# A change to a kernel

A Trainium2 kernel in Tile for eight cores. Each change is traced through the code before it is run; then its result is given, and at the end why.

## The inputs

From the reference program:

~~~python
kernel_name = 'mk_metaformer_d1_conv_nchw384_r2_16ce35'
~~~

The reference program's inputs, by name, type and shape, before any split over the cores:

~~~text
x: bfloat16 [16, 192, 32, 32]
L0_conv_temperature: bfloat16 [8, 1, 1]
L0_conv_qkv_w: bfloat16 [576, 192]
L0_conv_qkv_b: bfloat16 [576]
L0_conv_proj_w: bfloat16 [192, 192]
L0_conv_proj_b: bfloat16 [192]
L0_ffn_gate_w: bfloat16 [192, 4]
L0_ffn_gate_b: bfloat16 [4]
L0_ffn_w1: bfloat16 [4, 192, 768]
L0_ffn_b1: bfloat16 [4, 768]
L0_ffn_w2: bfloat16 [4, 768, 192]
L0_ffn_b2: bfloat16 [4, 192]
~~~

## The kernel

This version passes the check below. Parts that the changes do not touch are left out, as marked.

~~~python
import math
from concourse import bass, mybir
from concourse.masks import make_identity
BF = mybir.dt.bfloat16
F32 = mybir.dt.float32
I32 = mybir.dt.int32
ACT = mybir.ActivationFunctionType
OP = mybir.AluOpType
AX = mybir.AxisListType
ET = mybir.EngineType
def input_shard_spec():
    return {"x": (("core_a", "core_b", "hbm"), None, None, None)}
def kernel(tc, ins, outs):
# ... lines 14 to 18 left out
    PE, DVE, SC, POOL, SP = nc.tensor, nc.vector, nc.scalar, nc.gpsimd, nc.sync
    with (
        tc.sbuf_pool(name="const", bufs=1) as cp,
        tc.sbuf_pool(name="work", bufs=2) as wk,
        tc.sbuf_pool(name="small", bufs=4) as sm,
        tc.sbuf_pool(name="probs", bufs=6) as pp,
        tc.psum_pool(name="ps_s", bufs=3) as ps_s,
        tc.psum_pool(name="ps_o", bufs=1) as ps_o,
        tc.psum_pool(name="ps_m", bufs=1) as ps_m,
        tc.manual_schedule(engines={ET.PE, ET.Activation, ET.DVE, ET.Pool}),
    ):
# ... lines 30 to 59 left out
        wTp = cp.tile([96, 2, 2, 4, 32], BF, name="wTp")
        blk = cp.tile([128, 128], BF, name="blk")
        ones = cp.tile([96, 96], BF, name="ones")
        eps6 = cp.tile([96, 1], F32, name="eps6")
        make_identity(nc, ident[:])
        DVE.memset(ones[:], 1.0)
        DVE.memset(eps6[:], 1e-6)
        DVE.memset(wTp[:], 0.0)
        POOL.memset(blk[:], 0.0)
        for h in range(4):
# ... lines 70 to 76 stand in the diff
            return ps_m.tile(shape, dt, name=name, tag="m")
        def rsqrt(dst, src, shape, tag):
            y0 = sm.tile(shape, F32, name="y0", tag=tag + "y0", bufs=1)
            a = sm.tile(shape, F32, name="ra", tag=tag + "ra", bufs=1)
            y1 = sm.tile(shape, F32, name="y1", tag=tag + "y1", bufs=1)
            def guess():
                DVE.tensor_scalar(y0[:].bitcast(I32), src.bitcast(I32), -0.5, float(0x5F3759DF), OP.mult, OP.add)
            def it(cur, nxt):
                DVE.scalar_tensor_tensor(a[:], cur, -0.5, cur, OP.mult, OP.mult)
                DVE.tensor_tensor(a[:], a[:], src, OP.mult)
                DVE.scalar_tensor_tensor(nxt, a[:], 1.5, cur, OP.add, OP.mult)
            return [lambda: (guess(), it(y0[:], y1[:])), lambda: it(y1[:], dst)]
# ... lines 89 to 91 left out
        for i in range(8):
            PE.matmul(wps[:], warm[:, 0:128], warm[:], start=i == 0, stop=i == 7)
        def busy(n):
            for _ in range(n):
                PE.matmul(wps[:], warm[:, 0:128], warm[:], start=True, stop=True)
        wsum = sm.tile([96, 6], F32, name="wsum", bufs=1)
        wmean = sm.tile([96, 6], F32, name="wmean", bufs=1)
        wc = cp.tile([96, 6, 192], BF, name="wc")
        wT = cp.tile([96, 2, 576], BF, name="wT")
        def centre(ts, t0, n):
            DVE.tensor_reduce(wsum[:, t0 : t0 + n], wq[:, t0 : t0 + n, :], AX.X, OP.add)
            DVE.tensor_scalar(wmean[:, t0 : t0 + n], wsum[:, t0 : t0 + n], 1.0 / 192, None, OP.mult)
# ... lines 104 to 107 left out
        for cc in range(2):
            for i, t in enumerate((0, 2)):
                PE.transpose(psA[:, cc, i, :], wc[:, t, cc * 96 : (cc + 1) * 96], ident[0:96, 0:96])
# ... lines 111 to 119 left out
        for hf in range(2):
            sl = slice(hf * 512, hf * 512 + 512)
            s = ps_s.tile([96, 2, 512], F32, name="lnps", tag="s")
            for i, src in enumerate((xs[0], xsq)):
                for cc in range(2):
                    PE.matmul(s[:, i, :], ones[:], src[:, cc, sl], start=cc == 0, stop=cc == 1)
            st0.append(s)
        busy(10)
        m2 = [wk.tile([96, 512], F32, name="m2", tag="uqb") for _ in range(2)]
        var = [wk.tile([96, 512], F32, name="var", tag="urn") for _ in range(2)]
        rstd0 = [wk.tile([96, 512], BF, name="rstd0", tag="osb") for _ in range(2)]
# ... lines 131 to 156 left out
        flag = nc.values_load(
            tflagi[0:1, 0:1],
            engines=[ET.PE, ET.DVE],
            min_val=0,
            max_val=1,
            skip_runtime_bounds_check_because="the value is a comparison's 0 or 1",
# ... lines 163 to 165 left out
        sls = [slice(hf * 512, hf * 512 + 512) for hf in range(2)]
# ... lines 167 to 180 left out
        def unit_a(w, hf):
            sl = slice(hf * 512, hf * 512 + 512)
            s = ps_s.tile([128, 2, 512], F32, name="un", tag="s")
            for cc in range(2):
                PE.matmul(
                    s[:, 0, :],
                    wTp[:, cc, w, :, :].rearrange("p h d -> p (h d)"),
                    xn[:, cc, sl],
# ... lines 189 to 199 left out
        def unit_b(w, hf, u):
            s, sq, qb = u
            sl = slice(hf * 512, hf * 512 + 512)
            PE.matmul(s[:, 1, :], blk[:], sq[:], start=True, stop=True)
            rn = wk.tile([128, 512], F32, name="urn", tag="urn")
            SC.activation(rn[:], s[:, 1, :], ACT.Abs_reciprocal_sqrt)
            DVE.scalar_tensor_tensor(qkT[0][:, 2 * w, sl], rn[:], 1e12, qb[:], OP.min, OP.mult)
        def wt_prep(ts, dst):
            ps = ps_m.tile([96, 2, 2, 96], BF, name="wps", tag="m")
            for cc in range(2):
                for i, t in enumerate(ts):
                    PE.transpose(ps[:, cc, i, :], wc[:, t, cc * 96 : (cc + 1) * 96], ident[0:96, 0:96])
# ... lines 212 to 230 left out
        for b in range(2):
            POOL.memset(va[b][:, :, :, 24:32], 0.0)
            POOL.memset(va[b][:, :, :, 24:25], 1.0)
        qkn = cp.tile([128, 8, 4, 4, 32], BF, name="qkn")
        POOL.memset(qkn[:, :, :, :, 24:32], 0.0)
        POOL.memset(qkn[:, :, 2:4, :, 24:25], 1.0)
        sel4 = cp.tile([128, 4], BF, name="sel4")
        POOL.tensor_copy(sel4[:].unsqueeze(2), id24)
# ... lines 239 to 242 left out
        b1v = ins[f + "b1"].rearrange("e (j u q) -> u e j q", u=2, q=128)
# ... lines 244 to 255 left out
        POOL.memset(pb[:], 0.0)
        SP.dma_start(out=pb[24:25, :], in_=ins[p + "proj_b"][:].unsqueeze(0))
        bv = cp.tile([128, 2, 128], BF, name="bv")
        POOL.memset(bv[:], 0.0)
# ... lines 260 to 268 left out
        POOL.memset(gwb[:], 0.0)
        SP.dma_start(out=gwa[:], in_=ins[f + "gate_w"][0:128, :])
        SP.dma_start(out=gwb[0:63, :], in_=ins[f + "gate_w"][128:191, :])
        SP.dma_start(out=gwr[:], in_=ins[f + "gate_w"][191:192, :].broadcast_to([128, 4]))
        w2 = cp.tile([128, 4, 6, 192], BF, name="w2")
        for e in range(4):
            SP.dma_start(out=w2[:, e, :, :], in_=ins[f + "w2"][e].rearrange("(k p) c -> p k c", p=128))
        b2b = cp.tile([16, 4, 192], BF, name="b2b")
        POOL.memset(b2b[:], 0.0)
        for t in range(4):
            SP.dma_start(out=b2b[4 * t : 4 * t + 4, t, :], in_=ins[f + "b2"][:, :])
        aT = [cp.tile([128, 2, 512], BF, name=f"aT{k}") for k in range(2)]
# ... lines 281 to 287 stand in the diff
        pw = cp.tile([128, 2, 192], BF, name="pw")
        gws = {}
        def prep_wt(ts, g):
            def go():
                for t in ts:
                    if t % 2:
                        DVE.tensor_scalar(wc[:, t, :], wq[:, t, :], wmean[:, t : t + 1], None, OP.subtract)
                ps = mis([96, 2, 2, 96], BF, "wps")
                for cc in range(2):
                    for i, t in enumerate(ts):
                        PE.transpose(ps[:, cc, i, :], wc[:, t, cc * 96 : (cc + 1) * 96], ident[0:96, 0:96])
                for cc in range(2):
                    dst = wT[:, cc, 0:384].rearrange("p (w g o) -> p w g o", w=2, g=2)[:, :, g, :]
                    DVE.tensor_copy(dst, ps[:, cc, :, :])
            return go
        def prep_offsets():
            for t in range(8):
                POOL.tensor_copy(qkn[:, t, 0:2, :, 24], tneg[:].rearrange("p (g h) -> p g h", g=2))
        def prep_proj():
            wpp = cp.tile([96, 2, 8, 32], BF, name="wpp")
            POOL.memset(wpp[:], 0.0)
            DVE.tensor_copy(wpp[:, :, :, 0:24], wp[:].rearrange("p t (h d) -> p t h d", d=24))
            ps = mis([128, 2, 192], BF, "wps")
            for g in range(2):
                for t in range(2):
                    PE.transpose(
# ... lines 314 to 318 left out
        def prep_bias():
            ps = mis([128, 192], F32, "wps")
            for g in range(2):
                PE.matmul(ps[:], bv[:, g, :], pw[:, g, :], start=g == 0, stop=g == 1)
            t = sm.tile([128, 192], F32, name="pbt", bufs=1)
            DVE.tensor_tensor(t[:], ps[:], pb[:], OP.add)
            DVE.tensor_tensor(pw[:, 0, :], pw[:, 0, :], t[:], OP.add)
        def prep_w1(e, u, i, eng):
            wr = wrow[:, e, :].rearrange("p (j u q) -> p u j q", u=2, q=128)
            sl = slice(64 * u, 64 * u + (63 if i == 2 else 64))
            eng.tensor_tensor(w1x[sl, i, e, :, :], w1x[sl, i, e, :, :], wr[sl, u, :, :], OP.subtract)
        def prep_gates():
            ga = sm.tile([128, 4], F32, name="ga", bufs=1)
# ... lines 332 to 336 left out
            gb = sm.tile([64, 4], F32, name="gb", bufs=1)
# ... lines 338 to 348 left out
            gws["a"], gws["al"], gws["b"] = hi, lo, bb
        class Qk:
            def __init__(self, b):
                self.b = b
                self.qk = cp.tile([128, 8, 4, 96], BF, name=f"qk{b}", tag="qk")
# ... lines 354 to 356 left out
                self.red = []
            def square(self):
                self.x2 = cp.tile([96, 2, 1024], BF, name=f"xsq{self.b}", tag="hT1")
                for h in range(2):
                    sl = slice(h * 512, (h + 1) * 512)
                    POOL.tensor_tensor(self.x2[:, :, sl], xs[1][:, :, sl], xs[1][:, :, sl], OP.mult)
            def stats(self):
                ps = mis([128, 8, 4], F32, "stps")
                for t in range(8):
                    sl = slice(t * 128, (t + 1) * 128)
                    for cc in range(2):
                        PE.matmul(ps[:, t, 0:2], xs[1][:, cc, sl], ones[:, 0:2], start=cc == 0, stop=cc == 1)
                    for cc in range(2):
                        PE.matmul(ps[:, t, 2:4], self.x2[:, cc, sl], ones[:, 0:2], start=cc == 0, stop=cc == 1)
                self.st = sm.tile([128, 8, 4], F32, name="stsb", bufs=1)
                DVE.tensor_copy(self.st[:], ps[:])
            def stats_items(self):
                v2 = sm.tile([128, 8], F32, name="v2")
                def go():
                    mu = sm.tile([128, 8], F32, name="mu")
                    DVE.tensor_scalar(mu[:], self.st[:, :, 0], 1.0 / 192, None, OP.mult)
                    mu2 = sm.tile([128, 8], F32, name="mu2")
                    DVE.tensor_tensor(mu2[:], mu[:], mu[:], OP.mult)
                    vr = sm.tile([128, 8], F32, name="vr")
                    DVE.scalar_tensor_tensor(vr[:], self.st[:, :, 2], 1.0 / 192, mu2[:], OP.mult, OP.subtract)
                    DVE.tensor_scalar(v2[:], vr[:], 0.0, 1e-6, OP.max, OP.add)
                return [go] + rsqrt(self.rstd[:], v2[:], [128, 8], "st")
            def part(self, ts, runs, gs):
                src = xn if self.b == 0 else xs[1]
                n, nt = len(range(4)[gs]), len(ts)
                ps = mis([128, nt, n, 96], F32, "qkps")
                for j, t in enumerate(ts):
                    sl = slice(t * 128, (t + 1) * 128)
                    i = 0
                    for g0, ng in runs:
                        for cc in range(2):
                            PE.matmul(
                                ps[:, j, i : i + ng, :],
                                src[:, cc, sl],
# ... lines 396 to 399 left out
                        i += ng
                bias = qkvb[:].rearrange("p (g c) -> p g c", g=4)[:, gs, :]
                for j, t in enumerate(ts):
                    dst = self.qk[:, t, gs, :]
                    if self.b == 0:
                        DVE.tensor_tensor(dst, ps[:, j, :, :], bias, OP.add)
                    else:
                        DVE.scalar_tensor_tensor(
                            dst, ps[:, j, :, :], self.rstd[:, t : t + 1], bias, OP.mult, OP.add
                        )
# ... lines 410 to 428 stand in the diff
                        if g < 2:
                            tb = tempf[:, 4 * g : 4 * g + 4].unsqueeze(1).broadcast_to([128, 4, 4])
# ... lines 431 to 437 stand in the diff
                        qkn[:, t, g, :, 0:24],
                        self.qk[:, t, g, :].rearrange("p (h d) -> p h d", d=24),
                        self.rn[:, g, t, :].unsqueeze(2).broadcast_to([128, 4, 24]),
                        OP.mult,
                    )
            def trans(self, j, gs):
                n = len(range(4)[gs])
                ps = mis([128, n, 512], BF, "tps")
                for i, g in enumerate(range(4)[gs]):
                    for t in range(4):
                        PE.transpose(
                            ps[:, i, t * 128 : (t + 1) * 128],
                            qkn[:, j * 4 + t, g, :, :].rearrange("p h d -> p (h d)"),
                            ident[:],
                        )
                DVE.tensor_copy(qkT[self.b][:, gs, j * 512 : (j + 1) * 512], ps[:])
            def v(self, ts):
                src = xn if self.b == 0 else xs[1]
                ps = mis([128, len(ts), 192], F32, "vps")
                for j, t in enumerate(ts):
                    sl = slice(t * 128, (t + 1) * 128)
                    for cc in range(2):
                        PE.matmul(ps[:, j, :], src[:, cc, sl], wT[:, cc, 384:576], start=cc == 0, stop=cc == 1)
                if self.b == 0:
                    DVE.tensor_copy(
                        va[0][:, ts[0] : ts[-1] + 1, :, 0:24], ps[:].rearrange("p t (h d) -> p t h d", d=24)
                    )
                    return
                for j, t in enumerate(ts):
                    i = ps[:, j, :].rearrange("p (h d) -> p h d", d=24)
# ... lines 468 to 486 stand in the diff
            with tc.If(flag != 0):
                for g in gs:
                    for hh in range(4):
                        h = 4 * g + hh
                        r = slice(32 * hh, 32 * hh + 24)
                        for nt in nts:
                            ps = ps_s.tile([128, 2, 512], F32, name="mps", tag="s")
                            for m in range(2):
                                PE.matmul(
# ... lines 496 to 502 left out
                            DVE.tensor_scalar(mxb[:, h, nt : nt + 1], mx[:, h, nt : nt + 1], -1.0, None, OP.mult)
                for g in gs:
                    for nt in nts:
                        sl = slice(nt * 128, (nt + 1) * 128)
                        em = wk.tile([128, 4, 32], BF, name="emx", tag="usq")
                        DVE.memset(em[:], 0.0)
                        DVE.tensor_copy(em[:, :, 24], mxb[:, 4 * g : 4 * g + 4, nt])
                        ps = ps_s.tile([128, 128], F32, name="eps", tag="s")
                        PE.matmul(ps[:], em[:].rearrange("p h d -> p (h d)"), ident[:], start=True, stop=True)
# ... lines 512 to 558 stand in the diff
            w = 4 // blk[2]
            for u in range(w):
                for h in range(4):
                    PE.matmul(
                        o[32 * h : 32 * h + 32, 0:n],
                        va[b][:, mt + u, g * 4 + h, :],
                        pts[h // 2][:, h % 2, u * n : u * n + n],
                        start=mt + u == 0,
                        stop=mt + u == 7,
                        skip_group_check=True,
                    )
            if mt + w == 8:
                osb = wk.tile([128, 512], BF, name="osb", tag="osb")
                DVE.tensor_copy(osb[:, 0:n], o[:, 0:n])
                done(osb)
        def flush(n=1):
            while pend and n:
                pv(*pend.pop(0))
                n -= 1
        def quad(b, blk, g, mt, st):
            s_, t0, nt = blk
            q0 = (s_ % 2) * 512 + t0 * 128
            n = nt * 128
            tiles = []
            for hp in range(2):
                s = ps_s.tile([128, 2, 512], F32, name="s", tag="s")
                keep(s[:, 0, :])
                for j in range(2):
                    r = slice(32 * (2 * hp + j), 32 * (2 * hp + j) + 25)
                    for u in range(4 // nt):
                        PE.matmul(
                            s[:, j, u * n : u * n + n],
                            qkT[b][r, 2 + g, (mt + u) * 128 : (mt + u + 1) * 128],
                            qkT[b][r, g, q0 : q0 + n],
                            start=True,
                            stop=True,
                            skip_group_check=True,
                        )
                tiles.append(s)
            pts = []
            for hp in range(2):
# ... lines 600 to 617 stand in the diff
            cell = {}
            def den():
                ps = mis([128, 4 * nt], F32, "dnps")
                for nt_ in range(nt):
                    PE.matmul(
                        ps[:, nt_ * 4 : nt_ * 4 + 4],
                        osb[:, nt_ * 128 : (nt_ + 1) * 128],
                        sel4[:],
                        start=True,
                        stop=True,
                    )
# ... lines 629 to 635 stand in the diff
                ps = mis([128, n], F32, "bcps")
                for t in range(nt):
                    PE.matmul(
                        ps[:, t * 128 : (t + 1) * 128],
                        cell["r"][:, t * 4 : t * 4 + 4, :].rearrange("p h d -> p (h d)"),
                        ident[:],
                        start=True,
                        stop=True,
                    )
                DVE.tensor_tensor(aT[s_ % 2][:, g, c0 : c0 + n], osb[:, 0:n], ps[:], OP.mult)
            return [(100, 1, den), (128 * nt, 1, mul)]
        def proj_items(blk):
            s_, t0, nt = blk
            b, nh = s_ // 2, s_ % 2
            id_ = f"{s_}{t0}"
            mv = cp.tile([128, nt, 2], F32, name=f"mv{id_}", tag=f"mv{nt}")
            rs = cp.tile([128, nt], F32, name=f"rsn{id_}", tag=f"rsn{nt}")
            a, y, xr = aT[s_ % 2], yt, x1[s_]
            def proj(t):
                ps = mis([128, 2, 192], F32, "pps")
                for j in range(2):
                    c0 = (t0 + t + j) * 128
                    sl = slice(c0, c0 + 128)
                    xl = slice(nh * 512 + c0, nh * 512 + c0 + 128)
                    for g in range(2):
                        PE.matmul(
                            ps[:, j, :], a[:, g, sl], pw[:, g, :], start=g == 0, stop=False, skip_group_check=True
                        )
                    for cc in range(2):
                        PE.matmul(
# ... lines 666 to 672 left out
                DVE.tensor_copy(xr[:, t0 + t : t0 + t + 2, :], ps[:])
                for j in range(2):
                    st = sm.tile([128, 6], F32, name="st")
                    DVE.bn_stats(st[:], ps[:, j, :])
                    DVE.bn_aggr(mv[:, t + j, :], st[:])
            ve = sm.tile([128, nt], F32, name="ve", tag=f"ve{nt}")
            def var_eps():
                DVE.tensor_scalar(ve[:], mv[:, :, 1], 1e-5, None, OP.add)
            def norm(t):
                for c0, d0, n in ((0, 0, 128), (128, 256, 63)):
                    DVE.tensor_scalar(
                        y[:, t0 + t, d0 : d0 + n],
                        xr[:, t0 + t, c0 : c0 + n],
                        mv[:, t, 0:1],
                        rs[:, t : t + 1],
# ... lines 688 to 690 left out
            def dup(t):
                t2 = slice(t0 + t, t0 + t + 2)
                POOL.tensor_copy(y[:, t2, 128:192], y[:, t2, 64:128])
                POOL.tensor_copy(y[:, t2, 192:256], y[:, t2, 0:64])
                POOL.tensor_copy(y[:, t2, 320:383], y[:, t2, 256:319])
            def tr(c0, n):
                ps = mis([128, n, nt * 128], BF, "trps")
                for cc in range(n):
                    for t in range(nt):
                        PE.transpose(
                            ps[:, cc, t * 128 : (t + 1) * 128],
# ... lines 702 to 708 stand in the diff
            for t in range(nt):
                its.append((0, 0, lambda t=t: norm(t)))
                if t % 2:
                    its.append((0, 0, lambda t=t: dup(t - 1)))
            if nt == 4:
                its += [(1000, 1, lambda: tr(0, 2)), (500, 0, lambda: tr(2, 1))]
            else:
                its += [(750, 1, lambda: tr(0, 3))]
            return its
        def gate_items(blk):
            s_, t0, nt = blk
            cell = {}
            gk = gat[s_]
            b3 = [128, nt, 4]
            def tmp(shape, name):
                return sm.tile(shape, F32, name=name, tag=f"{name}{nt}", bufs=2)
            def gates():
# ... lines 726 to 734 stand in the diff
                gs = cell["s"]
                m1 = tmp([128, nt], "m1")
                DVE.tensor_reduce(m1[:], gs[:], AX.X, OP.max)
                sc = cell["c"] = tmp(b3, "sc")
                DVE.tensor_tensor(sc[:], gs[:], m1[:].unsqueeze(2).broadcast_to(b3), OP.subtract)
                ex = tmp(b3, "ex")
                POOL.tensor_tensor(
                    ex[:].rearrange("p t e -> p (t e)"),
                    econ[:, 0 : 4 * nt],
# ... lines 744 to 765 left out
            def g2b():
# ... lines 767 to 773 left out
                DVE.tensor_tensor(
                    gk[:, t0 : t0 + nt, :], em[:], rd[:].unsqueeze(2).broadcast_to(b3), OP.mult
                )
            def g3():
                gb = sm.tile([128, 4 * nt], BF, name="gb", tag=f"gb{nt}", bufs=2)
                DVE.tensor_copy(gb[:], gk[:, t0 : t0 + nt, :].rearrange("p t e -> p (t e)"))
                ps = mis([4 * nt, 128], BF, "gtps")
                PE.transpose(ps[:], gb[:], ident[:])
                gT = cell["t"] = cp.tile([16, 128], BF, name=f"gT{s_}{t0}", tag="gT")
                DVE.tensor_copy(gT[0 : 4 * nt, :], ps[:])
            def g4(h):
                ps = mis([128, 2, 192], F32, "gbps")
                for j in range(2):
                    PE.matmul(
                        ps[:, j, :],
                        cell["t"][0 : 4 * nt, :],
                        b2b[0 : 4 * nt, 2 * h + j, :],
                        start=True,
                        stop=True,
                    )
# ... lines 794 to 800 stand in the diff
            s_, t0, nt = blk
            n, c0 = nt * 128, t0 * 128
            if c == 0 and t0 == 0:
                hT[s_] = cp.tile([128, 24, 512], BF, name=f"hT_{s_}", tag=f"hT{s_ % 2}")
            s = ps_s.tile([128, 2, 512], F32, name="s", tag="s")
            w = 4 // nt
            for u in range(w):
                e, jp = (c * w + u) // 3, (c * w + u) % 3
                for i in range(3):
                    for j, r in enumerate((slice(0, 64), slice(64, 128))):
# ... lines 811 to 817 stand in the diff
            dst = hT[s_][:, 2 * w * c : 2 * w * c + 2 * w, c0 : c0 + n]
            SC.activation(
                dst.rearrange("p (u j) q -> p j u q", j=2), s[:].rearrange("p j (u q) -> p j u q", u=w), ACT.Gelu
            )
        ots = {}
        def ffn2(blk, t, es):
            s_ = blk[0]
            if s_ not in ots:
                ots[s_] = cp.tile([128, 4, 192], BF, name=f"ot{s_}", tag="ot", bufs=2)
            ps = mis([128, len(es), 192], F32, "f2ps")
            sl = slice(t * 128, (t + 1) * 128)
            for i, e in enumerate(es):
                for q in range(6):
                    PE.matmul(ps[:, i, :], hT[s_][:, e * 6 + q, sl], w2[:, e, q, :], start=q == 0, stop=q == 5)
            for i, e in enumerate(es):
                dst = ots[s_][:, t, :] if e == 3 else x1[s_][:, t, :]
                DVE.scalar_tensor_tensor(
                    dst, ps[:, i, :], gat[s_][:, t, e : e + 1], x1[s_][:, t, :], OP.mult, OP.add
                )
        def fin(s_, t0, n):
            ps = mis([96, 2, n * 128], BF, "trps")
            for t in range(n):
                for cc in range(2):
                    PE.transpose(
                        ps[:, cc, t * 128 : (t + 1) * 128], ots[s_][:, t0 + t, cc * 96 : (cc + 1) * 96], ident[:]
                    )
            send(s_, ps, t0 * 128, n * 128)
        def ffn2_items(blk):
            s_, t0, nt = blk
            items = []
            for t in range(t0, t0 + nt):
                items += [(1150, 0, lambda t=t, e=e: ffn2(blk, t, (e, e + 1))) for e in (0, 2)]
                if t % 2:
                    items.append((500, 1, lambda t=t: fin(s_, t - 1, 2)))
            return items
        ov = out.rearrange("(r b) (c p) h w -> b p r c (h w)", b=2, p=96)
        def send(k, ps, c0, n):
            b, nh = k // 2, k % 2
            i = state["sent"] = state["sent"] + 1
            mine = cp.tile([96, 2, n], BF, name=f"mine{i}", tag=f"mine{i % 2}")
            every = cp.tile([96, 8, 2, n], BF, name=f"every{i}", tag=f"every{i % 2}")
            DVE.tensor_copy(mine[:], ps[:])
            with tc.collective(replica_groups=[list(range(8))], shared_outs=[every[:]], sems=1) as cc:
                (recv,) = cc.sems
                cc.remote_dma_broadcast_einops(every[:], mine[:], remote_sem=recv, repeat="R p c f -> S p R c f")
                cc.wait_inc(recv, 16, acquire=[every[:]])
# ... lines 864 to 922 stand in the diff
                quad(b, blk, g, mt, st)
# ... lines 924 to 955 stand in the diff
~~~

## The check

Each version is built for the chip and then run in the instruction-level simulator with its race detector on. The run must end, and the outputs must be finite and agree with the reference within bounds. A version can fail by a data race, a semaphore race, a deadlock, NaN or inf, wrong values, a read of memory that it has not written, or a refusal by the build. The simulator fills memory that was never written with NaN and refuses most reads of bytes that still belong to an earlier tile. Tile gives a tile its slot at its first write; tiles of one tag take their slots in the order in which the code first writes them, while other ready work may be reordered; a deadlock over slots is found when the kernel is built.

## Change 1, to the kernel above

~~~diff
--- before.py
+++ after.py
@@ -70,7 +70,7 @@
             POOL.memset(blk[32 * h : 32 * h + 24, 32 * h : 32 * h + 32], 1.0)
         id24 = ident[:].rearrange("p (h d) -> p h d", d=32)[:, :, 24:25]
         POOL.tensor_copy(blk[:].rearrange("p (h d) -> p h d", d=32)[:, :, 24:25], id24)
-        state = {"due": 0, "set": [], "bank": "m", "open": False, "sent": -1}
+        state = {"due": 0, "set": [], "more": 0, "bank": "m", "open": False, "sent": -1}
         def mis(shape, dt, name):
             if state["bank"] == "s":
                 return ps_s.tile(shape, dt, name=name, tag="s")
@@ -281,7 +281,7 @@
         yt = cp.tile([128, 4, 384], BF, name="yt")
         POOL.memset(yt[:, :, 319:320], 1.0)
         POOL.memset(yt[:, :, 383:384], 1.0)
-        yT = cp.tile([128, 3, 512], BF, name="yT")
+        yT = [cp.tile([128, 3, 512], BF, name="yT0")]
         x1 = [cp.tile([128, 4, 192], F32, name=f"x1_{k}", tag=f"x1_{k % 3}") for k in range(4)]
         hT = {}
         gat = [cp.tile([128, 4, 4], F32, name=f"gat{k}") for k in range(4)]
@@ -410,19 +410,21 @@
                     sqt = wk.tile([128, n, 96], BF, name="sqt", tag="sqt", bufs=4)
                     POOL.tensor_tensor(sqt[:], dst, dst, OP.mult)
                     self.red.append((t, gs, sqt))
-            def reduce(self, left=0):
-                while len(self.red) > left:
-                    t, gs, sqt = self.red.pop(0)
+            def reduce(self, left=0, j=None):
+                red = [r for r in self.red if j is None or r[0] // 4 == j]
+                for r in red[: len(red) - left]:
+                    self.red.remove(r)
+                    t, gs, sqt = r
                     DVE.tensor_reduce(
                         self.n2[:, gs, t, :], sqt[:].rearrange("p g (h d) -> p g h d", d=24), AX.X, OP.add
                     )
             def norm_items(self, gs, t0):
                 n = len(range(4)[gs])
                 ts = slice(t0, t0 + 4)
-                nn = sm.tile([128, n, 4, 4], F32, name="nn", tag=f"nn{n}", bufs=1)
-                rs = sm.tile([128, n, 4, 4], F32, name="rs", tag=f"rs{n}", bufs=1)
+                nn = sm.tile([128, n, 4, 4], F32, name="nn", tag=f"nn{n}{t0}", bufs=1)
+                rs = sm.tile([128, n, 4, 4], F32, name="rs", tag=f"rs{n}{t0}", bufs=1)
                 def floor():
-                    self.reduce()
+                    self.reduce(0, t0 // 4)
                     DVE.tensor_scalar(nn[:], self.n2[:, gs, ts, :], 1e-24, None, OP.max)
                 def fin():
                     for i, g in enumerate(range(4)[gs]):
@@ -431,7 +433,7 @@
                             POOL.tensor_tensor(self.rn[:, g, ts, :], rs[:, i, :, :], tb, OP.mult)
                         else:
                             POOL.tensor_copy(self.rn[:, g, ts, :], rs[:, i, :, :])
-                return [floor] + rsqrt(rs[:], nn[:], [128, n, 4, 4], f"nr{n}") + [fin]
+                return [floor] + rsqrt(rs[:], nn[:], [128, n, 4, 4], f"nr{n}{t0}") + [fin]
             def scale(self, t, gs, eng):
                 for g in range(4)[gs]:
                     eng.tensor_tensor(
@@ -468,19 +470,19 @@
                     DVE.tensor_scalar(va[1][:, t, :, 0:24], i, self.rstd[:, t : t + 1], None, OP.mult)
             def job(self, runs, gs, j, trs, per):
                 n = len(range(4)[gs])
-                its = []
+                parts, its = [], []
                 for t in range(j * 4, j * 4 + 4, per):
                     def go(ts=tuple(range(t, t + per))):
                         self.part(ts, runs, gs)
                         self.reduce(2)
-                    its.append((110 * n * per, 0, go))
+                    parts.append((96 * n * per, 0, go))
                 for i, fn in enumerate(self.norm_items(gs, j * 4)):
                     its.append((0, 1 if i in (0, 2) else 0, fn))
                 for t in range(j * 4, j * 4 + 4):
                     its.append((0, 0, lambda t=t: self.scale(t, gs, POOL if t % 2 else DVE)))
                 for i, tr in enumerate(trs):
-                    its.append((300 * len(range(4)[tr]), 2 if i == 0 else 0, lambda tr=tr: self.trans(j, tr)))
-                return its
+                    its.append((512 * len(range(4)[tr]), 2 if i == 0 else 0, lambda tr=tr: self.trans(j, tr)))
+                return parts, its
         mx = cp.tile([128, 8, 8], F32, name="mx")
         mxb = cp.tile([128, 8, 8], BF, name="mxb")
         def fallback(b, gs, nts):
@@ -512,47 +514,61 @@
                         DVE.scalar_tensor_tensor(
                             qkT[b][:, g, sl], qkT[b][:, g, sl], m24n[:, 0:1], ps[:], OP.mult, OP.add
                         )
-        urgent, later, back = [], [], []
-        pend = []
-        fs = {"now": 0, "u": 0, "l": 0, "cols": 0}
+        back, pend = [], []
+        qs = {key: [] for key in ("v0", "prep", "proj", "gate", "a0", "a1", "b0", "b1", "stat", "part", "v", "ffn2")}
+        last = {key: 0 for key in qs}
+        fs = {"now": 0, "cols": 0}
         KEEP = 800
-        def ready_head(key):
-            lst = urgent if key == "u" else later
-            return lst[0] if lst and fs["now"] - fs[key] >= lst[0][1] else None
+        def head(key):
+            lst = qs[key]
+            return lst[0] if lst and fs["now"] - last[key] >= lst[0][1] else None
         def run(key):
-            c, gap, fn = (urgent if key == "u" else later).pop(0)
-            fs[key] = fs["now"]
+            c, gap, fn = qs[key].pop(0)
+            last[key] = fs["now"]
             fn()
         def free_items():
-            for key in ("u", "l"):
-                while ready_head(key) and ready_head(key)[0] == 0:
+            for key in qs:
+                while head(key) and head(key)[0] == 0:
                     run(key)
-        def slot(keys=("u", "l")):
+        def pick(most=9999):
+            for key in qs:
+                it = head(key)
+                if it and it[0] <= most:
+                    fs["cols"] += it[0]
+                    run(key)
+                    free_items()
+                    return True
+            return False
+        def slot(two=False):
             fs["now"] += 1
             if back:
                 back.pop(0)()
             free_items()
             fs["cols"] = 0
-            for key in keys:
-                if ready_head(key):
-                    fs["cols"] = ready_head(key)[0]
-                    run(key)
-                    free_items()
-                    break
+            pick()
+            if two:
+                state["bank"] = "s"
+                pick()
+                state["bank"] = "m"
         def keep(dst):
             n = min(512, KEEP - fs["cols"])
             if n > 0:
                 PE.matmul(dst[:, 0:n], warm[:, 0:128], warm[:, 0:n], start=True, stop=True, skip_group_check=True)
-            fs["cols"] = max(fs["cols"] + n, fs["cols"])
+                fs["cols"] += n
         banks_all = ["m", "s", "s", "s"]
-        def wide(fn):
-            banks_all.append(banks_all.pop(0))
-            state["bank"] = banks_all[-1]
-            fn()
-            state["bank"] = "m"
-        def drain(lst):
-            while lst:
-                wide(lst.pop(0)[2])
+        def wide(n=1):
+            for _ in range(n):
+                fs["now"] += 1
+                banks_all.append(banks_all.pop(0))
+                state["bank"] = banks_all[-1]
+                free_items()
+                pick()
+                state["bank"] = "m"
+        def left(keys):
+            return [it for key in keys for it in qs[key] if it[0]]
+        def finish(keys):
+            while any(qs[key] for key in keys):
+                wide()
         def pv(st, mt, pts):
             blk, b, g, o, done = st
             n = blk[2] * 128
@@ -600,18 +616,16 @@
                 pt = pp.tile([128, 2, 512], BF, name="pt", tag="pt")
                 SC.activation(pt[:], tiles[hp][:], ACT.Exp)
                 pts.append(pt)
+            two = False
             if state["due"]:
-                work = [it for it in later if it[0]]
-                n_due = max([i + 1 for i, it in enumerate(work) if it in state["set"]] + [0])
-                if n_due + sum(1 for it in urgent if it[0]) > state["due"]:
-                    slot()
+                two = len(left(state["set"])) + state["more"] > state["due"]
                 state["due"] -= 1
             if len(pend) >= 2:
                 flush()
             if mt == 0:
                 st[3] = ps_o.tile([128, 512], F32, name="o", tag="o")
             pend.append((st, mt, pts))
-            slot()
+            slot(two)
         def norm_items(blk, g, osb):
             s_, t0, nt = blk
             n, c0 = nt * 128, t0 * 128
@@ -629,7 +643,7 @@
                 r = sm.tile([128, 16], F32, name="rden")
                 DVE.reciprocal(r[:, 0 : 4 * nt], ps[:])
                 rb = cell["r"] = wk.tile([128, 16, 32], BF, name="rdenb", tag="rdenb")
-                (DVE if s_ == 3 else POOL).tensor_copy(
+                DVE.tensor_copy(
                     rb[:, 0 : 4 * nt, :], r[:, 0 : 4 * nt].unsqueeze(2).broadcast_to([128, 4 * nt, 32])
                 )
             def mul():
@@ -702,7 +716,7 @@
                             y[:, t0 + t, (c0 + cc) * 128 : (c0 + cc + 1) * 128],
                             ident[:],
                         )
-                DVE.tensor_copy(yT[:, c0 : c0 + n, t0 * 128 : (t0 + nt) * 128], ps[:])
+                DVE.tensor_copy(yT[s_ % 2][:, c0 : c0 + n, t0 * 128 : (t0 + nt) * 128], ps[:])
             its = [(1000, 1 if t == 0 else 0, lambda t=t: proj(t)) for t in range(0, nt, 2)]
             for i, fn in enumerate([var_eps] + rsqrt(rs[:], ve[:], [128, nt], f"ln{nt}")):
                 its.append((0, 1 if i in (0, 2) else 0, fn))
@@ -726,9 +740,9 @@
                 ps = mis(b3, F32, "gps")
                 for t in range(nt):
                     sl = slice((t0 + t) * 128, (t0 + t + 1) * 128)
-                    PE.matmul(ps[:, t, :], yT[:, 0, sl], gws["a"][:], start=True, stop=False)
-                    PE.matmul(ps[:, t, :], yT[:, 0, sl], gws["al"][:], start=False, stop=False)
-                    PE.matmul(ps[:, t, :], yT[:, 2, sl], gws["b"][:], start=False, stop=True)
+                    PE.matmul(ps[:, t, :], yT[s_ % 2][:, 0, sl], gws["a"][:], start=True, stop=False)
+                    PE.matmul(ps[:, t, :], yT[s_ % 2][:, 0, sl], gws["al"][:], start=False, stop=False)
+                    PE.matmul(ps[:, t, :], yT[s_ % 2][:, 2, sl], gws["b"][:], start=False, stop=True)
                 gs = cell["s"] = tmp(b3, "gs")
                 DVE.tensor_copy(gs[:], ps[:])
             def g1():
@@ -794,7 +808,13 @@
                 t2 = slice(t0 + 2 * h, t0 + 2 * h + 2)
                 DVE.tensor_tensor(x1[s_][:, t2, :], x1[s_][:, t2, :], ps[:], OP.add)
             its = [(150, 0, gates), (0, 1, g1), (0, 0, g1b), (0, 3, g2), (0, 0, g2b), (100, 1, g3)]
-            return its + [(400, 1 - h, lambda h=h: g4(h)) for h in range(nt // 2)]
+            its += [(400, 1 - h, lambda h=h: g4(h)) for h in range(nt // 2)]
+            return its + [(0, 0, lambda: half_done(blk))]
+        halves = {}
+        def half_done(blk):
+            halves[blk] = halves.get(blk, 0) + 1
+            if halves[blk] == 2:
+                qs["ffn2"].extend(ffn2_items(blk))
         econ = cp.tile([128, 16], F32, name="econ")
         DVE.memset(econ[:], math.e)
         def ffn1_chunk(blk, c):
@@ -811,7 +831,7 @@
                         PE.matmul(
                             s[:, j, u * n : u * n + n],
                             w1x[r, i, e, jp, :],
-                            yT[r, i, c0 : c0 + n],
+                            yT[s_ % 2][r, i, c0 : c0 + n],
                             start=i == 0,
                             stop=i == 2,
                         )
@@ -864,59 +884,68 @@
             for c in range(2):
                 SP.dma_start(out=ov[b, :, :, c, nh * 512 + c0 : nh * 512 + c0 + n], in_=every[:, :, c, :])
         q0, q1 = Qk(0), Qk(1)
+        yT.append(cp.tile([128, 3, 512], BF, name="yT1", tag="qk"))
         odd = slice(1, 4, 2)
-        vs = [(450, 0, lambda t=t: q0.v((t, t + 1))) for t in range(0, 8, 2)]
-        j0, j1 = (q0.job([(1, 1), (3, 1)], odd, j, [odd], 2) for j in range(2))
-        later += [vs[0], (350, 0, prep_wt((1, 3), 1)), (0, 0, prep_offsets), j0[0], vs[1], j0[1], vs[2]]
-        later += j0[2:4] + [j1[0], vs[3], j1[1]] + j0[4:-1] + j1[2:-1] + [j0[-1], j1[-1]]
-        b1_items = [(0, 0, q1.square), (350, 0, prep_wt((0, 2), 0)), (300, 1, prep_proj), (200, 1, prep_bias)]
-        b1_items += [(0, 0, prep_gates), (700, 1, q1.stats)] + [(0, 1, fn) for fn in q1.stats_items()]
+        def spawn(key, lst):
+            return (0, 0, lambda: qs[key].extend(lst))
+        def v_items(q):
+            return [(450, 0, lambda t=t: q.v((t, t + 1))) for t in range(0, 8, 2)]
+        jobs0 = [q0.job([(1, 1), (3, 1)], odd, j, [odd], 2) for j in range(2)]
+        qs["v0"] += [(c, min(i, 1), fn) for i, (c, gap, fn) in enumerate(v_items(q0))]
+        qs["part"] += [(300, 0, prep_wt((1, 3), 1)), (0, 0, prep_offsets)]
         for j in range(2):
-            jb = q1.job([(0, 4)], slice(0, 4), j, [slice(g, g + 1) for g in (2, 3, 0, 1)], 1)
-            b1_items += jb[:-8]
-            b1_items += [(450, 0, lambda t=t: q1.v((t, t + 1))) for t in range(j * 4, j * 4 + 4, 2)]
-            b1_items += jb[-8:]
+            end = [(0, 0, lambda: setattr(q0, "done", True))] if j else []
+            qs["part"] += jobs0[j][0] + [spawn(f"a{j}", jobs0[j][1] + end)]
+        q0.done = False
+        jobs1 = [q1.job([(0, 4)], slice(0, 4), j, [slice(2, 4), slice(0, 2)], 1) for j in range(2)]
+        parts1 = []
+        for j in range(2):
+            parts1 += jobs1[j][0] + [spawn(f"b{j}", jobs1[j][1])]
+        def start_b1():
+            qs["stat"] += [(0, 0, q1.square), (300, 0, prep_wt((0, 2), 0)), (700, 2, q1.stats)]
+            qs["stat"] += [(0, 1, fn) for fn in q1.stats_items()] + [spawn("part", parts1), spawn("v", v_items(q1))]
+            qs["prep"] += [(400, 0, prep_proj), (400, 1, prep_bias), (0, 0, prep_gates)]
+            for e in range(4):
+                for u in range(2):
+                    for i in range(3):
+                        eng = POOL if (u + i) % 2 else DVE
+                        back.append(lambda e=e, u=u, i=i, eng=eng: prep_w1(e, u, i, eng))
         ready = []
         def after(blk, g):
             def done(osb):
-                urgent.extend(norm_items(blk, g, osb))
+                qs["proj"].extend(norm_items(blk, g, osb))
                 if g == 1:
-                    urgent.extend(proj_items(blk))
-                    urgent.append((0, 0, lambda: ready.append(blk)))
+                    qs["proj"].extend(proj_items(blk))
+                    qs["proj"].append((0, 0, lambda: ready.append(blk)))
             return done
         def ffn_block(blk):
-            urgent.extend(gate_items(blk))
+            qs["gate"].extend(gate_items(blk))
             for c in range(12):
                 ffn1_chunk(blk, c)
                 if c:
                     flush()
                     slot()
-            later.extend(ffn2_items(blk))
+            half_done(blk)
         blocks = [(0, 0, 4), (1, 0, 4), (2, 0, 4), (3, 0, 2), (3, 2, 2)]
         seq = [(0, 0), (1, 0), (0, 1), (1, 1), (2, 0), (2, 1), (3, 0), (3, 1), (4, 0), (4, 1)]
-        b0_items = list(later)
-        later += b1_items
-        for e in range(4):
-            for u in range(2):
-                for i in range(3):
-                    eng = POOL if (u + i) % 2 else DVE
-                    back.append(lambda e=e, u=u, i=i, eng=eng: prep_w1(e, u, i, eng))
-        def finish(lst):
-            while any(it in lst for it in later):
-                wide(later.pop(0)[2])
+        set0 = ("v0", "part", "a0", "a1")
+        set1 = ("stat", "part", "v", "b0", "b1")
         for i, (k, g) in enumerate(seq):
             blk = blocks[k]
             s_, t0, nt = blk
             b = s_ // 2
             if i == 0:
                 fallback(0, (0,), range(8))
-                state["due"], state["set"] = 16, b0_items
+                state.update(due=16, set=set0, more=2)
+            elif i == 1:
+                start_b1()
             elif i == 2:
-                finish(b0_items)
+                while not q0.done:
+                    wide()
                 fallback(0, (1,), range(8))
-                state["due"], state["set"] = 16, b1_items
+                state.update(due=16, set=set1 + ("prep", "proj"), more=2)
             elif i == 4:
-                finish(b1_items)
+                finish(set1)
                 fallback(1, (0, 1), range(8))
             st = [blk, b, g, None, after(blk, g)]
             for mt in range(0, 8, 4 // nt):
@@ -924,32 +953,19 @@
                 if ready and ready[0][0] < 3 and not back and i >= 4:
                     ffn_block(ready.pop(0))
         flush(9)
-        if len(ready) and ready[0][0] < 3:
+        while ready[0][0] < 3:
             ffn_block(ready.pop(0))
         A, B = blocks[3:]
-        mid = gate_items(A)
+        qs["gate"].extend(gate_items(A))
         for c in range(6):
-            if urgent:
-                wide(urgent.pop(0)[2])
-            while urgent and not urgent[0][0]:
-                urgent.pop(0)[2]()
             ffn1_chunk(A, c)
-            if later:
-                wide(later.pop(0)[2])
-            elif mid:
-                wide(mid.pop(0)[2])
-        while urgent:
-            wide(urgent.pop(0)[2])
-            if mid:
-                wide(mid.pop(0)[2])
-        drain(later)
-        mid += ffn2_items(A) + gate_items(B)
+            wide(2)
+        half_done(A)
+        while B not in ready:
+            wide()
+        qs["gate"].extend(gate_items(B))
         for c in range(6):
             ffn1_chunk(B, c)
-            if mid:
-                wide(mid.pop(0)[2])
-            while mid and not mid[0][0]:
-                mid.pop(0)[2]()
-        drain(mid)
-        for it in ffn2_items(B):
-            wide(it[2])
+            wide(2)
+        half_done(B)
+        finish(qs)
~~~

### Trace

1. Hunks in order.
- `state` gains `"more"`.
- `yT` becomes a list; `yT1` joins const tag `qk`.
- `reduce` gains a `j` filter; tags `nn`, `rs`, `nr` gain `t0`.
- `job` returns `parts, its`.
- The `urgent`/`later` lists become the dict `qs`, with `pick`, `slot(two)`, `wide(n)`, `left`, `finish`.
- `quad` computes `two`; `den` copies on DVE.
- `yT[s_ % 2]` appears in `tr`, `gates` and `ffn1_chunk`.
- `half_done` spawns ffn2 items.
- The drivers (queue filling, seq loop, tail) are rewritten.

2. `reduce(2)`: can `red[: len(red) - left]` go wrong when negative? With one entry it is `red[:-1]`, empty; with none, empty. `self.red.remove(r)` compares tuples whose first field `t` differs within one Qk, so the right tuple goes. For b=0 two parts of two `t` leave at most four `sqt` live before `reduce(2)`, and `sqt` has `bufs=4`. For b=1 the peak is three. `floor` calls `self.reduce(0, t0 // 4)`, so every `n2` column of its half is written before it is read.

3. The new tags (`nn20`, `nn24`, `nn40`, `nn44` and the like) let halves overlap without sharing a slot. Growth: five tiles of 128 B for n=2 and five of 256 B for n=4, 1920 B per partition. `yT1` is 3072 B inside a 6144 B slot. The total cannot be formed from the printed lines.

4. First trips, i=0 (slots 1-8). Queue `v0` runs at slots 1-4, one per slot. `pv` for mt=0 comes in the third quad, after `v0[0]` and `v0[1]`; mt=2 comes in the fifth, after `v0[1]`. Every `va[0]` block is written before its `pv`. Slot 5 is `prep_wt` and `prep_offsets`, slots 6-7 the j=0 parts, then `a0` is spawned. Slot 8 runs `floor` and picks a j=1 part.

5. i=1 (slots 9-16). `start_b1` adds prep and stat. Picks are roughly: 9 `prep_proj`, 10 `prep_bias` and `prep_gates`, 11-12 den and mul of (0,0), 13 the `a0` trans, 14 `prep_wt((0, 2), 0)`, 15 the last part (spawning `a1`), 16 `stats`. `prep_wt((0,2),0)` writes only g=0 columns of `wT`, while b=0 parts read `runs` (1,1),(3,1): disjoint. `pw` is written by `prep_proj` before `prep_bias` adds to it.

6. i=2 entry: `while not q0.done: wide()`. Can it spin for ever? `wide` increments `now`, so gaps expire: the `a1` tail finishes about slot 19 and the `setattr` item has zero cost. `fallback(0, (1,))` and group 1 thus follow both odd transposes. `stats_items` finish before `part` and `v` are spawned, so `rstd` precedes its use.

7. i=2 and i=3 (slots 20-35). q1 parts run about 20-27 and its first write of `qk1` follows the last scale reading `qk0`. b0 and b1 transposes run about 29-32, each 2 groups of 512 bf16, 2048 B: one bank. `finish(set1)` at i=4 completes any rest before `fallback(1, ...)`. `back` has 24 items and `slot` is called 8 times in each of i=1, 2, 3, so it is empty at slot 35.

8. Does `yT1` take the `qk` slot too early? Its first write is block 1's `tr`. Block 1's g=1 `done` fires in a `pv` issued after i=4 begins, since `pend` holds two entries at the end of i=3. That is after `finish(set1)`, hence after all `qk1` readers have been issued. Order in the tag is qk0, qk1, yT1; no cycle.

9. i=4: block 0 is ready by about slot 34, so `ffn_block` runs after the first quad, slots 37-47. The proj items of block 1 take the first picks; `gates` of block 0 reads `yT[0]` about slot 41, while block 1's `tr` writes `yT[1]`. This is what the double buffer is for. `g4(1)` lands in slot 48, and the second `half_done` queues ten ffn2 items. Block 1's `ffn_block` takes 49-59 and queues ten more.

10. Slot deadlock by lowest-priority `ffn2`? `x1[3]` shares `x1_0` with `x1[0]`, and `hT_2` shares `hT0` with `hT_0`. The twenty items run about 50-74. Block 2's projection begins about 77, its `ffn_block` after slot 82, and A's `proj` about 87. Block 0's ten are over near 62, block 1's by 74, so every old reader is issued before the new tile's first write, with eight or more slots to spare. Block 2's `tr` overwrites `yT[0]` about 81-82, long after block 0's gates and ffn1; A's writes `yT[1]` about 90, after block 1's.

11. Block 2's `ffn_block` takes 83-93. `osb` has two buffers: A's g=0 tile is unread until 83 and the g=1 tile arrives then; the next comes at 98. No third one is live. `pp` holds six: at most two pending pairs plus the new pair.

12. Tail. `while ready[0][0] < 3` needs a nonempty list: A was appended about slot 90. `hT[3]` takes `hT1` after block 1's ffn2. B is appended by the zero-cost item closing its proj list, so `while B not in ready` ends. `halves` reaches 2 for each block once the gate item and the explicit call have both run, in either order, so `gat` and `x1` are ready before `ffn2`. `finish(qs)` rechecks after an ffn2 spawn, so nothing is lost.

13. PSUM: each second pick uses one `ps_s` tile, and the quad's Exp reads are already issued, so a slot of the three always frees. `keep` writes only when n > 0, and the real start matmuls overwrite it. `den`'s copy on DVE has SBUF operands, legal.

14. The riskiest new access is the write of `yT1` in the `qk` slot, closed by `finish(set1)` at i=4; next is `x1[3]` against late ffn2, closed by the slot count. The unseen SBUF total leaves a small doubt about 1920 B. No fault was met; a pass is the forecast.

Verdict before the run: it passes the check (chance of passing: 85 in 100).

### Result

The version passed the check.

## Why change 1 passed

A near version read memory that it had not written, or went out of bounds:

~~~text
concourse.bass_interp.WorkerFailure: Worker process crashed during simulation: 1 (exit code 1), 2 (exit code 1), 3 (exit code 1), 4 (exit code 1), 5 (exit code 1), 6 (exit code 1), 7 (exit code 1), 8 (exit code 1)
Worker 1 raised RuntimeError: Attempt to read data for sbuf tensor va0_329 (id: 60) accessed memory that's partially uninitialized
(The other workers' errors are in this exception's `raised`, and on stderr.)
~~~

From that version to this one (the hunks that bear on the fault; 7 others are left out):

~~~diff
--- before.py
+++ after.py
@@ -516,5 +516,5 @@
                         )
         back, pend = [], []
-        qs = {key: [] for key in ("proj", "gate", "a0", "a1", "b0", "b1", "stat", "part", "v", "prep", "ffn2")}
+        qs = {key: [] for key in ("v0", "prep", "proj", "gate", "a0", "a1", "b0", "b1", "stat", "part", "v", "ffn2")}
         last = {key: 0 for key in qs}
         fs = {"now": 0, "cols": 0}
@@ -891,8 +892,10 @@
             return [(450, 0, lambda t=t: q.v((t, t + 1))) for t in range(0, 8, 2)]
         jobs0 = [q0.job([(1, 1), (3, 1)], odd, j, [odd], 2) for j in range(2)]
-        qs["v"] += v_items(q0)
+        qs["v0"] += [(c, min(i, 1), fn) for i, (c, gap, fn) in enumerate(v_items(q0))]
         qs["part"] += [(300, 0, prep_wt((1, 3), 1)), (0, 0, prep_offsets)]
         for j in range(2):
-            qs["part"] += jobs0[j][0] + [spawn(f"a{j}", jobs0[j][1])]
+            end = [(0, 0, lambda: setattr(q0, "done", True))] if j else []
+            qs["part"] += jobs0[j][0] + [spawn(f"a{j}", jobs0[j][1] + end)]
+        q0.done = False
         jobs1 = [q1.job([(0, 4)], slice(0, 4), j, [slice(2, 4), slice(0, 2)], 1) for j in range(2)]
         parts1 = []
~~~

The place most easily broken is the first use of `va[0]`. In block 0 `nt` is 4, so each quad advances `mt` by one. `pend` holds two entries, so the third quad issues `pv` for mt=0, after only two calls of `slot`. By then `q0.v((0, 1))` must have written `va[0]`.

`pick` walks `qs` in key order and takes the first ready head. With `"v0"` as first key, and gaps set by `min(i, 1)`, slots 1 to 4 run the four V items. Tiles 0 and 1 are written in slot 1, 2 and 3 in slot 2, and `pv` needs mt=2 only in the fifth quad.

In the near version those items went in by `qs["v"] += v_items(q0)`, and `"v"` stood after `"part"`. Slots 1 and 2 took `prep_wt((1, 3), 1)` and the first q0 part, so `pv` for mt=0 read columns that no instruction had written. The message names `va0` as "partially uninitialized". Partially fits the code: `POOL.memset` had filled columns 24:32, while 0:24 come from `v` alone.

The rule is the code's queue order plus the simulator's refusal of unwritten bytes. A wait cannot help, because the write is issued after the read.

On a chip. No chip run of this version is shown, and a pass in the simulator leaves that open.

The trace in hindsight. The forecast was right. Step 4 decided it: "Every `va[0]` block is written before its `pv`". Step 7's "i=2 and i=3 (slots 20-35)" is one too high. The last q0 part runs in slot 15, its second pick starts `floor`, and the `a1` transpose runs in the second of two `wide` calls, at count 18, so these quads are 19 to 34. For the same reason step 9's "slots 37-47" is 36 to 46, after the first quad of i=4. The later counts given without "about" are one too high as well: step 7's "empty at slot 35", step 9's slot 48 and "49-59", step 10's "after slot 82", and step 11's 83, "83-93" and 98. The order found stands. The SBUF total left open in steps 3 and 14 is settled by the pass for the build.

To carry over. When work moves between priority queues that are drained one item per slot, count the slots before the first consumer and check that its producer is picked within them.
